# A change to a kernel

A Trainium2 kernel in raw Bass. Each change is traced through the code before it is run; then its result is given, and at the end why.

## The inputs

The reference program's inputs, by name, type and shape:

~~~text
x: float32 [6250, 128]
src: int32 [200000]
dst: int32 [200000]
edge_attr_32: float32 [200000, 32]
L0_gnn_W1: float32 [128, 128]
L0_gnn_b1: float32 [128]
L0_gnn_W2: float32 [128, 128]
L0_gnn_b2: float32 [128]
L1_gnn_W1: float32 [160, 128]
L1_gnn_b1: float32 [128]
L1_gnn_W2: float32 [256, 128]
L1_gnn_b2: float32 [128]
~~~

## The kernel

This version passes the check below. Parts that the changes do not touch are left out, as marked.

~~~python
from contextlib import ExitStack
import concourse.bass as bass
from concourse import mybir
F32 = mybir.dt.float32
BF16 = mybir.dt.bfloat16
F16 = mybir.dt.float16
I32 = mybir.dt.int32
ALU = mybir.AluOpType
ACT = mybir.ActivationFunctionType
AX = mybir.AxisListType
P = 128
N = 6250
E = 200000
D = 128
DE = 32
GB = 4
NG = 13
NB = GB * NG
NP = NB * P
GN = GB * P
TC = 4
CE = TC * P
SLOTS = 8
HALF = SLOTS // 2
NCH = 392
NT = NCH * TC
EP = NT * P
# ... lines 28 to 47 left out
CW = 64
SB = (N + P - 1) // P
RANGES = 16
RT = 34
DT = RANGES * RT
ROW_WORDS = DE + 2
RANGE_ROWS = P * SB
# ... lines 55 to 59 left out
UNIT_TILES = [4, 3] * 7
DU = len(UNIT_TILES)
FIRST_TURN = DT // (SLOTS * TC)
EARLY = 1
PACED = (11, 4)
KEYS = W * SB
# ... lines 66 to 80 left out
def build(nc, t, out):
    with ExitStack() as ctx:
# ... lines 83 to 86 left out
        def sem(name):
            return ctx.enter_context(nc.semaphore(name))
        tables = [nc.dram_tensor(f"table{k}", (NP, D), F32, kind="Internal").ap() for k in range(3)]
# ... lines 90 to 98 left out
        ident, iota, partition, spare_row = consts[:, 0:P], consts[:, P:2 * P], consts[:, 2 * P:2 * P + 1], consts[:, 2 * P + 1:kept]
# ... lines 100 to 112 left out
        edge_w = sb("edge_w", [P, TC, D])
# ... lines 114 to 123 left out
        def carve(columns, dt=F32):
            a = used[0]
            used[0] += columns
            assert used[0] <= SB * STRIP
            return region_a[:, a:a + columns].bitcast(dt)
# ... lines 129 to 132 left out
        hot_lo = carve(HT * P, BF16).rearrange("p (s t n) -> p s t n", s=2, t=HT)
        hot_hi = carve(HT * NB, BF16).rearrange("p (s t n) -> p s t n", s=2, t=HT)
        tile_min = carve(NT, I32)
        tile_max = carve(NT, I32)
        rows_i = carve(CQ * CE, I32)
        part_columns = region_a[:, VB * 2 * P:VB * 3 * P].bitcast(I32)
        assert VB * 5 * P <= SB * STRIP
        split_edges = region_a[:, 0:VB * 2 * P].rearrange("p (v k e) -> p v k e", v=VB, k=2)
        used[0] = 0
        counts = [carve(SB * STRIP // 2, BF16).rearrange("p (h d) -> p h d", h=SB) for _ in range(2)]
        used[0] = 0
        h2 = carve(NP)
        attr = carve(SLOTS * P).rearrange("p (s d) -> p s d", s=SLOTS)
        block_attr = carve(SB * DE)
        landed = carve(SB * ROW_WORDS, I32).rearrange("p (b c) -> p b c", c=ROW_WORDS)
# ... lines 148 to 153 stand in the diff
        x1 = region_b[:, 0:NB * D].rearrange("p (b d) -> p b d", d=D)
        a = SB * P
        blank = region_b[:, a:a + SB * ROW_WORDS].bitcast(I32)
        a += SB * ROW_WORDS
        block_of_edge = region_b[:, a:a + DT // 2].bitcast(BF16)
        a += DT // 2
        edge_src = region_b[:, a:a + DT].bitcast(I32)
        a += DT
        slot_f = [region_b[:, a + j * RANK_BATCH * RT:a + (j + 1) * RANK_BATCH * RT] for j in range(3)]
        assert a + 3 * RANK_BATCH * RT <= NB * PARTS * D // 2
        a = NB * D
        source_hot = [region_b[:, a + j * 512:a + (j + 1) * 512] for j in range(2)]
        target_hot = [region_b[:, a + (2 + j) * 512:a + (3 + j) * 512] for j in range(2)]
        block_msgs = [region_b[:, a + (4 + j) * 512:a + (5 + j) * 512] for j in range(2)]
        attr_turned = [region_b[:, a + 6 * 512 + j * P:a + 6 * 512 + (j + 1) * P] for j in range(2)]
# ... lines 169 to 182 left out
        messages_of = region_c[:, 0:NB * D].rearrange("p (b d) -> p b d", d=D)
# ... lines 184 to 203 left out
        idx = sb("idx", [P, 2, HALF * TC], I32)
# ... lines 205 to 210 left out
        rows = sb("rows", [P, SLOTS, TC * D])
        onehot = sb("onehot", [P, 2, TC, CW])
# ... lines 213 to 229 left out
        def by_node(slots):
            return [a.rearrange("p (b d) -> p b d", d=D) for a in slots]
        normed, tab, own = by_node(pair(0)), by_node(pair(2)), by_node(pair(4))
        feat = pair(6)
        searched_out, greatest = rows_flat[:, 0:NT], rows_flat[:, NT:2 * NT]
        rest = [onehot_x[:], onehot[:].rearrange("p k t n -> p (k t n)").rearrange("p (b d) -> p b d", d=D)]
        ps_sum = [ps("ps_sum0", [P, 512]), ps("ps_sum1", [P, 512])]
        ps_extra = ps("ps_extra", [P, 512])
        ps_pre = [ps("ps_pre0", [P, 512]), ps("ps_pre1", [P, 512])]
        ps_turn = ps("ps_turn", [P, 512])
        ps_node = ps("ps_node", [P, 512])
        ps_feat = ps("ps_feat", [P, 512])
        turn_bank, node_bank, own_bank = [ps_turn, ps_pre[0]], [ps_node, ps_pre[1]], [ps_feat, ps_extra]
        count_banks = [ps_pre[0], ps_pre[1], ps_turn, ps_extra]
        loaded = sem("loaded")
        setup_ready = sem("setup_ready")
# ... lines 246 to 251 stand in the diff
        before_ready = sem("before_ready")
        starts_ready = sem("starts_ready")
        edges_read = sem("edges_read")
        searched = sem("searched")
        tiles_found = sem("tiles_found")
        node_tiles_gathered = sem("node_tiles_gathered")
        per_node_ready = sem("per_node_ready")
# ... lines 259 to 269 left out
        held = dict.fromkeys(("dve", "act", "pool", "sp"), sem("held"))
# ... lines 271 to 293 left out
        C = {k: sem(f"count_{k}") for k in ("hot", "built", "evacuated", "stored_a", "stored_b", "loaded_a", "loaded_b")}
# ... lines 295 to 301 left out
        def gather_sems(name, every=True, apart=HALF):
            gathered = [sem(f"gathered_{s}_{name}") for s in range(SLOTS // apart)]
            return {"every": every, "apart": apart, "gathered": gathered} | {k: sem(f"{k}_{name}") for k in (
# ... lines 305 to 308 left out
        msg_pass = gather_sems("msg", True, 1)
        attr_loaded = [sem("attr_loaded_a"), sem("attr_loaded_b")]
        pre_ready = sem("pre_ready")
        rows_added = sem("rows_added")
        msgs_ready = sem("msgs_ready")
        B = {k: sem(f"block_{k}") for k in ("landed", "prepared", "turned", "spread", "attr", "source", "pre",
# ... lines 315 to 351 left out
        def _(sp):
            sp.dma_start(rows_i[0:CR, :], t["dst_rows"].rearrange("r q e -> r (q e)")).then_inc(rows_loaded, 16)
            sp.dma_start(edge_src, t["src_t"][:, 0:DT]).then_inc(loaded, 16)
# ... lines 355 to 359 left out
            sp.dma_start(msg_w[:], t["L1_gnn_W1"][0:D, :]).then_inc(loaded, 16)
            sp.dma_start(msg_b[:], t["L1_gnn_b1"].rearrange("(a d) -> a d", a=1).to_broadcast([P, D])).then_inc(loaded, 16)
            sp.dma_start(upd_w[:], t["L1_gnn_W2"].rearrange("(k p) d -> p k d", k=2)).then_inc(loaded, 16)
            def load_bias(name):
                sp.dma_start(bias_row[:], t[name].rearrange("(a d) -> a d", a=1).to_broadcast([P, D])).then_inc(bias_loaded, 16)
# ... lines 365 to 369 left out
            sp.dma_start(tile_min, tiles_dram[0:1, :].to_broadcast([P, NT])).then_inc(tiles_moved, 16)
            sp.dma_start(tile_max, tiles_dram[1:2, :].to_broadcast([P, NT])).then_inc(tiles_moved, 16)
# ... lines 372 to 377 left out
            for j in range(TC):
                sp.dma_start(edge_w[DE * j:DE * (j + 1), j, :], t["L1_gnn_W1"][D:D + DE, :]).then_inc(edge_w_loaded, 16)
# ... lines 380 to 385 left out
            def store_table(n):
                table = tables[n].rearrange("(g b p) d -> g p b d", b=GB, p=P)
                for g in range(NG):
                    sp.wait_ge(G["tab"], group(n, g) + 1)
                    sp.dma_start(table[g], messages_of[:, g * GB:(g + 1) * GB] if n == 2 else tab[g % 2]
                                 ).then_inc(tab_stored[g % 2], 16)
            def load_blocks(k):
# ... lines 393 to 426 stand in the diff
                                 ).then_inc(e["idx_" + "ab"[h]], 16)
                for h in range(2):
                    load_indices(turn_at(first, 0), h)
                with sp.Fori(0, turns) as i:
                    for h in range(2):
                        if messages:
                            sp.wait_ge(e["added"], i * SLOTS + HALF * (h + 1))
                            sp.dma_start(attr[:, h * HALF:(h + 1) * HALF],
                                         t["attr_t"][:, bass.ds(turn_at(first, i) * SLOTS + h * HALF, HALF)]
                                         ).then_inc(attr_loaded[h], 16)
                    for h in range(2):
                        for s in range(h * HALF, (h + 1) * HALF, e["apart"]):
                            sp.wait_ge(e["gathered"][s // e["apart"]], (i + 1) * (16 * TC * e["apart"]))
                        load_indices(turn_at(first, i) + 1, h)
                for h in range(2):
                    sp.wait_ge(e["idx_" + "ab"[h]], turns * 16 + 16)
                    sp.sem_inc(held["sp"], 1)
# ... lines 444 to 461 left out
                    flagged = sp.value_load(flag[0:1, 0:1], min_val=0, max_val=1)
                else:
                    with sp.If(flagged < 1):
                        shared(n)
                with sp.If(flagged > 0):
                    full(n)
            sp.wait_ge(dense_done, 2)
# ... lines 469 to 474 stand in the diff
                load_mixed()
            with sp.If(flagged > 0):
                load_edges(msg_pass, 0, TURNS, True)
            rows_out = out.rearrange("(g b p) d -> g p b d", b=GB, p=P)
            for g in range(NG):
                sp.wait_ge(fin["out"], g + 1)
                sp.dma_start(rows_out[g], normed[g % 2]).then_inc(fin[f"stored_{g % 2}"], 16)
# ... lines 482 to 484 left out
        def _(pool):
            def gather_turn(e, n, i):
                for h in range(2):
                    pool.wait_ge(e["idx_" + "ab"[h]], i * 16 + 16)
                    for k in range(HALF * TC):
                        s, j = h * HALF + k // TC, k % TC
                        if j == 0:
                            pool.wait_ge(e["added"], i * SLOTS + s + 1)
                            pool.sem_inc(held["pool"])
                        nc.gpsimd.indirect_dma_start(
                            rows[:, s, j * D:(j + 1) * D], None, tables[n],
                            bass.IndirectOffsetOnAxis(ap=idx[:, h, k:k + 1], axis=0),
                        ).then_inc(e["gathered"][s // e["apart"]], 16)
# ... lines 498 to 503 stand in the diff
            def scatter(r, pace=lambda k: None):
                pool.wait_ge(ranked, r + 1)
                pool.wait_ge(rows_staged[r % 2], 16 * (r // 2 + 1))
                for k in range(RT):
                    if k == RT // 2 and 1 <= r < RANGES - 1:
                        pool.wait_ge(scattered[(r - 1) % 4], ((r - 1) // 4 + 1) * RT * 16)
                        stage(r + 1)
                    pace(k)
                    nc.gpsimd.indirect_dma_start(
                        permuted, bass.IndirectOffsetOnAxis(ap=slot_of_edge[:, r * RT + k:r * RT + k + 1], axis=0),
# ... lines 514 to 524 left out
            with pool.If(mixed < 1):
                tiles = t["dst_rows"].rearrange("r q (t e) -> (r q t) e", e=P)
                for q, blocks in enumerate(SEARCHES):
                    pool.wait_ge(tiles_found, q + 1)
                    for b in blocks:
                        nc.gpsimd.indirect_dma_start(
                            node_tiles[:, b].bitcast(I32), None, tiles,
                            bass.IndirectOffsetOnAxis(ap=tile_of_i[:, b:b + 1], axis=0)).then_inc(node_tiles_gathered, 16)
            pool.wait_ge(blanked, 16 * (RANGES + 1))
            scatter(0)
            pool.wait_ge(starts_moved, 16)
            for b in range(VB):
                nc.gpsimd.indirect_dma_start(
                    visit_start[:, b:b + 1], None, starts_dram,
                    bass.IndirectOffsetOnAxis(ap=visit_plan[:, 0, b:b + 1], axis=0)).then_inc(starts_gathered, 16)
            pool.wait_ge(visit_rows_ready, 1)
            for b in range(VB):
                nc.gpsimd.indirect_dma_start(
                    visit_edges[:, b].rearrange("p k e -> p (k e)"), None, t["edge_rows"],
                    bass.IndirectOffsetOnAxis(ap=visit_row[:, b:b + 1], axis=0)).then_inc(visits_gathered, 16)
            for r in range(1, EARLY):
                scatter(r)
            for n in range(2):
# ... lines 548 to 550 left out
                if n == 0:
# ... lines 552 to 556 left out
                    with pool.If(turns > 1):
                        with pool.Fori(1, turns) as i:
# ... lines 559 to 561 left out
                else:
                    with pool.If(flagged < 1):
                        gather(shared_passes[n], n, pool.value_load(turns_i[0:1, 1:2], min_val=1, max_val=TURNS))
                        for r in range(EARLY + PACED[0], RANGES):
                            scatter(r, lambda k: beside_strips((r - EARLY - PACED[0]) * RT + k))
                with pool.If(flagged > 0):
                    gather(full_passes[n], n, TURNS)
                    if n:
                        for r in range(EARLY + PACED[0], RANGES):
# ... lines 571 to 577 stand in the diff
        def _(pe):
            mm = nc.tensor.matmul
            pe.wait_ge(loaded, 16 * N_LOADS)
            pe.wait_ge(setup_ready, 1)
            mixed = mixed_of(pe)
            with pe.If(mixed > 0):
                mm(ps_node[:, 0:NB], zero_bf[:], zero_bf[:, 0:NB], start=True, stop=False, skip_group_check=True)
                pe.sem_inc(hist_used, 2)
                with pe.Fori(0, HSTEPS) as i:
                    for s in range(2):
                        pe.wait_ge(lo_ready, i * 2 + s + 1)
                        pe.wait_ge(hi_ready, i * 2 + s + 1)
                        for j in range(HT):
                            last = mm(ps_node[:, 0:NB], hot_lo[:, s, j], hot_hi[:, s, j], start=False, stop=False,
                                      skip_group_check=True)
                        last.then_inc(hist_used, 1)
# ... lines 594 to 596 left out
                mm(ps_turn[:, 0:NB], above, count[:], start=True, stop=True).then_inc(before_ready, 1)
                mm(ps_feat[:, 0:NB], ones[:], count[:], start=True, stop=True).then_inc(before_ready, 1)
            rank_banks = [ps_pre[0], ps_pre[1], ps_turn, ps_feat]
            def sum_ranks(r):
                pe.wait_ge(rank_hot, r + 1)
                for c, (t0, t1) in enumerate(TILE_GROUPS):
# ... lines 603 to 606 left out
                    mm(out_cols, minus_upto[:], tile_first(block_hot[r % 2])[:, t0:t1], start=False, stop=True).then_inc(rank_summed, 1)
# ... lines 608 to 610 left out
            nc.tensor.transpose(ps_sum[0][0:NB, 0:P], starts[:, 0], ident).then_inc(starts_turned, 1)
            for r in range(RANKS_BEFORE_STARTS, RANKS_BEFORE_STARTS + 2):
                sum_ranks(r)
            with pe.If(mixed < 1):
                pe.wait_ge(per_node_ready, 1)
                nc.tensor.transpose(ps_sum[1][:, 0:SB], per_node[:], ident[0:SB, 0:SB]).then_inc(per_node_turned, 1)
            for r in range(RANKS_BEFORE_STARTS + 2, RANGES):
                sum_ranks(r)
            def turn(to, of):
                for b in range(GB):
                    last = nc.tensor.transpose(to[:, b * P:(b + 1) * P], of(b), ident)
                return last
            def node_phase(n):
                def turned(g):
# ... lines 625 to 629 left out
                    turn(turn_bank[g % 2], lambda b: normed[g % 2][:, b]).then_inc(G["turned"], 1)
                def products(g):
# ... lines 632 to 636 left out
                    for b in range(GB):
                        last = mm(node_bank[g % 2][:, b * D:(b + 1) * D], feat[g % 2][:, b * P:(b + 1) * P], w, start=True, stop=True)
                    last.then_inc(G["products"], 1)
                def own_turned(g):
# ... lines 641 to 644 left out
                    turn(own_bank[g % 2], lambda b: own[g % 2][:, b]).then_inc(G["own_turned"], 1)
                def back(g):
                    if g >= 2:
                        pe.wait_ge(G["x1"], g - 1)
                    turn(own_bank[g % 2], lambda b: agg[:, g * GN + b * P:g * GN + (b + 1) * P]).then_inc(G["back"], 1)
# ... lines 650 to 665 left out
            def sum_chunk(e, i, s, lhs):
                c = i * SLOTS + s
                if e["every"]:
                    more = pe.value_load(chunk_window[0:1, 1, bass.ds(c, 1)], min_val=0, max_val=NP // CW)
                    with pe.If(more > 0):
                        a = pe.value_load(chunk_window[0:1, 2, bass.ds(c, 1)], min_val=0, max_val=NCH * (NP // CW))
                        with pe.Fori(0, more) as k:
                            pe.wait_ge(e["x_onehot"], a + k + 2)
                            pe.wait_ge(e["x_added"], a + k + 1)
                            for j in range(TC):
                                last = mm(ps_extra[:, 0:CW], lhs[:, j * D:(j + 1) * D], onehot_x[:, j, 0:CW], start=(j == 0), stop=(j == TC - 1))
                            last.then_inc(e["x_summed"], 1)
                pe.wait_ge(e["added"], c + 7)
                pe.wait_ge(e["onehot"], c + 1)
                for j in range(TC):
                    last = mm(ps_sum[s % 2][:, 0:CW], lhs[:, j * D:(j + 1) * D], onehot[:, s % 2, j, 0:CW], start=(j == 0), stop=(j == TC - 1))
# ... lines 682 to 702 left out
            def build_window(w):
# ... lines 704 to 706 left out
                for at in range(first, end):
                    u, j = at // UNIT, at % UNIT
                    if j == 0:
                        pe.wait_ge(C["hot"], u + 1)
# ... lines 711 to 726 left out
            def shared(n):
# ... lines 728 to 757 left out
                else:
                    for k in range(STRIPS):
                        use, buf = k // 2, k % 2
                        if use:
                            pe.wait_ge(C["loaded_" + "ab"[buf]], use * 16)
# ... lines 763 to 778 left out
            for b in range(VB):
                if b >= 2:
                    pe.wait_ge(visits_copied, b - 1)
                for k in range(2):
                    last = nc.tensor.transpose(ps_sum[b % 2][:, k * P:(k + 1) * P], split_edges[:, b, k], ident)
                last.then_inc(visits_turned, 1)
# ... lines 785 to 787 left out
            mm(ps_turn[0:1, 0:P], found[:, 0:1], ident, start=True, stop=True).then_inc(most_turned, 1)
            mm(ps_extra[0:1, 0:1], found[:, 3:4], ones[:, 0:1], start=True, stop=True).then_inc(most_turned, 1)
            pe.wait_ge(flag_ready, 2)
            flagged = pe.value_load(flag[0:1, 0:1], min_val=0, max_val=1)
            with pe.If(flagged > 0):
                full(0)
            node_phase(1)
            with pe.If(flagged < 1):
                shared(1)
            with pe.If(flagged > 0):
# ... lines 798 to 804 stand in the diff
                def products_of(k, c):
                    s = c % SLOTS
                    if s % HALF == 0:
                        pe.wait_ge(attr_loaded[s // HALF], (k * 2 + c // SLOTS) * 16 + 16)
                    pe.wait_ge(rows_added, k * (2 * SLOTS) + c + 1)
# ... lines 810 to 827 stand in the diff
                        last = mm(ps_turn[:, j * P:(j + 1) * P], block_lo[:, b0 + j:b0 + j + 1].to_broadcast([P, P]), ident_bf[:],
                                  start=True, stop=True)
                    last.then_inc(B["spread"], 1)
# ... lines 831 to 841 stand in the diff
                    b0, n = unit_tiles(u)
                    pe.wait_ge(B["msgs"], k * DU + u + 3)
                    pe.wait_ge(B["target"], k * DU + u + 1)
                    if u == 0:
                        pe.wait_ge(B["added"], k + 1)
                    for j in range(n):
# ... lines 848 to 865 stand in the diff
                messages_mixed()
            with pe.If(flagged > 0):
                pe.sem_inc(msg_pass["summed"], 2)
                with pe.Fori(0, TURNS) as i:
                    edge_turn(msg_pass, i, True)
            for g in range(NG):
                pe.wait_ge(fin["free"], max(g, 1))
                for b in range(GB):
                    mm(node_bank[g % 2][:, b * D:(b + 1) * D], h2[:, g * GN + b * P:g * GN + (b + 1) * P], upd_w[:, 0],
                       start=True, stop=True)
                for b in range(GB):
                    last = mm(own_bank[g % 2][:, b * D:(b + 1) * D], agg[:, g * GN + b * P:g * GN + (b + 1) * P], upd_w[:, 1],
                              start=True, stop=True)
                last.then_inc(fin["multiplied"], 1)
        @block.scalar
        def _(act):
            def hold(s, value):
                act.wait_ge(s, value)
                act.sem_inc(held["act"], 1)
# ... lines 885 to 893 left out
            def node_phase(n):
# ... lines 895 to 898 left out
                def features(g):
# ... lines 900 to 908 left out
                    if n == 2:
                        nc.scalar.activation(h2[:, g * GN:(g + 1) * GN], turn_bank[g % 2][:], ACT.Relu).then_inc(G["h2"], 1)
                def part(g, j):
# ... lines 912 to 917 left out
                    nc.scalar.activation(parts[:, g * GB:(g + 1) * GB, j], of, ACT.Copy).then_inc(G["part"], 1)
                def own_columns(g):
                    hold(G["own_turned"], group(n, g) + 1)
                    nc.scalar.activation(agg[:, g * GN:(g + 1) * GN], own_bank[g % 2][:], ACT.Copy).then_inc(G["own"], 1)
# ... lines 922 to 955 left out
            def strip_begins(strip):
                if strip >= 2:
                    act.wait_ge(applied[strip % 2], strip // 2)
                    act.wait_ge(C["stored_" + "ab"[strip % 2]], strip // 2 * 16)
                    act.sem_inc(held["act"], 1)
            def strip_ends(strip):
                act.wait_ge(C["evacuated"], strip * SW + (SW + BANKS))
                act.dma_start(counts_dram[strip], counts[strip % 2].rearrange("p h d -> p (h d)")
                              ).then_inc(C["stored_" + "ab"[strip % 2]], 16)
            def shared(n):
# ... lines 966 to 969 left out
                else:
                    act.wait_ge(C["stored_a"], 8 * STRIPS)
                    act.wait_ge(C["stored_b"], 8 * STRIPS)
                    with act.Fori(1, STRIPS // 2) as use:
                        for buf in range(2):
                            strip = ((use - 1) * 2 + buf).with_bounds(min_val=0, max_val=STRIPS - 3 + buf)
                            act.wait_ge(applied[buf], use + STRIPS // 2)
                            act.dma_start(counts[buf].rearrange("p h d -> p (h d)"),
                                          counts_dram[bass.ds(strip, 1)].rearrange("a p c -> (a p) c")
                                          ).then_inc(C["loaded_" + "ab"[buf]], 16)
            act.wait_ge(blanked, 16 * (RANGES + 1))
            node_phase(0)
            shared(0)
            act.wait_ge(flag_ready, 2)
            flagged = act.value_load(flag[0:1, 0:1], min_val=0, max_val=1)
            node_phase(1)
            with act.If(flagged < 1):
                shared(1)
            act.wait_ge(x_loaded, 32)
# ... lines 989 to 995 stand in the diff
                    nc.scalar.activation(rows[:, c % SLOTS], rows[:, c % SLOTS], ACT.Relu).then_inc(msgs_ready, 1)
                def take_attr(k, u):
# ... lines 998 to 1017 stand in the diff
                e = msg_pass
                with act.Fori(0, TURNS) as i:
                    for s in range(SLOTS):
                        act.wait_ge(rows_added, i * SLOTS + s + 3)
                        nc.scalar.activation(rows[:, s], rows[:, s], ACT.Relu).then_inc(msgs_ready, 1)
                act.wait_ge(e["added"], SLOTS + NCH)
            with act.If(flagged < 1):
# ... lines 1025 to 1028 left out
        def _(dve):
# ... lines 1030 to 1035 left out
            def hold(s, value):
                dve.wait_ge(s, value)
                dve.sem_inc(held["dve"], 1)
            v.memset(edge_w[:], 0.0).then_inc(dve_did, 1)
# ... lines 1040 to 1082 left out
            def slots_of(last):
                rank, slot, over = slot_f
                first = last + 1 - RANK_BATCH
                dve.wait_ge(rank_taken, (last + 1) * len(TILE_GROUPS))
# ... lines 1087 to 1233 left out
            def mean_and_variance(a, n, g):
# ... lines 1235 to 1240 left out
                for b in range(GB):
                    last = v.bn_aggr(moments[:, g % 2, b], stats[:, b])
                last.then_inc(G["moments"], 1)
            def normalise(a, n, g):
# ... lines 1245 to 1251 left out
                for b in range(GB):
                    last = v.tensor_scalar(normed[g % 2][:, b], a[:, g * GN + b * P:g * GN + (b + 1) * P],
                                           moments[:, g % 2, b, 0:1], rstd[:, g % 2, b:b + 1], ALU.subtract, ALU.mult)
                last.then_inc(G["normed"], 1)
            def node_phase(n):
                def add_x(g):
                    dve.wait_ge(G["back"], g + 1)
                    for b in range(GB):
                        cols = slice(g * GN + b * P, g * GN + (b + 1) * P)
                        last = v.scalar_tensor_tensor(out=region_b[:, cols], in0=own_bank[g % 2][:, b * P:(b + 1) * P],
# ... lines 1262 to 1280 left out
                def add_bias(g):
# ... lines 1282 to 1284 left out
                    for b in range(GB):
                        last = v.scalar_tensor_tensor(out=own[g % 2][:, b], in0=bias_row[:], scalar=root[:, g * GB + b:g * GB + b + 1],
# ... lines 1287 to 1327 left out
            def edge_turn(e, i, first, messages=False):
                bases = [None] * SLOTS
                if not e["every"]:
                    _, bases = nc.values_load_multi_w_load_instructions(
                        chunk_window[0:1, 0, bass.ds(turn_at(first, i) * SLOTS, SLOTS)], engines=[mybir.EngineType.DVE],
                        min_val=0, max_val=NP - P)
                def hot(s):
                    at = turn_at(first, i) * SLOTS + s
                    if e["every"]:
                        bases[s] = dve.value_load(chunk_window[0:1, 0, bass.ds(at, 1)], min_val=0, max_val=NP - P)
                    v.tensor_tensor(onehot[:, s % 2, :, 0:CW], iota[:, None, 0:CW].to_broadcast([P, TC, CW]),
                                    dst_rel[:, bass.ds(at * TC, TC)].unsqueeze(2).to_broadcast([P, TC, CW]),
                                    ALU.is_equal).then_inc(e["onehot"], 1)
                    if messages:
                        add_products(s, i * SLOTS + s, (i + 1) * (16 * TC))
                def add(s):
                    c = i * SLOTS + s
                    at = turn_at(first, i) * SLOTS + s
                    if e["every"]:
                        more = dve.value_load(chunk_window[0:1, 1, bass.ds(at, 1)], min_val=0, max_val=NP // CW)
                        with dve.If(more > 0):
                            a = dve.value_load(chunk_window[0:1, 2, bass.ds(at, 1)], min_val=0, max_val=NCH * (NP // CW))
                            v.tensor_copy(iota_x[:], iota)
                            dve.drain()
                            with dve.Fori(0, more) as k:
                                v.tensor_scalar(iota_x[:], iota_x[:], float(CW), None, ALU.add)
                                dve.drain()
                                v.tensor_tensor(onehot_x[:, :, 0:CW], iota_x[:, None, 0:CW].to_broadcast([P, TC, CW]),
                                                dst_rel[:, bass.ds(at * TC, TC)].unsqueeze(2).to_broadcast([P, TC, CW]),
                                                ALU.is_equal).then_inc(e["x_onehot"], 1)
                                dve.wait_ge(e["x_summed"], a + k + 1)
                                w = agg[:, bass.ds((bases[s] + k * CW + CW).with_bounds(min_val=0, max_val=NP - CW), CW)]
                                v.tensor_tensor(w, w, ps_extra[:, 0:CW], ALU.add).then_inc(e["x_added"], 1)
                                dve.drain()
                    dve.wait_ge(e["summed"], c + 3)
                    dve.wait_ge(e["added"], c + SLOTS)
                    w = agg[:, bass.ds(bases[s], CW)]
                    v.tensor_tensor(w, w, ps_sum[s % 2][:, 0:CW], ALU.add).then_inc(e["added"], 1)
# ... lines 1366 to 1370 left out
            def add_products(s, c, landed_at):
                dve.wait_ge(pre_ready, c + 1)
                dve.wait_ge(msg_pass["gathered"][s], landed_at)
                v.tensor_tensor(rows[:, s], rows[:, s], ps_pre[s % 2][:], ALU.add).then_inc(rows_added, 1)
            def start_pass(e):
                dve.sem_inc(e["added"], SLOTS)
# ... lines 1377 to 1474 left out
            for b in range(VB):
                dve.wait_ge(visits_turned, b + 1)
                v.tensor_copy(visit_lo[:, b * P:(b + 1) * P], ps_sum[b % 2][:, 0:P])
                v.tensor_copy(visit_keys[:, b * P:(b + 1) * P], ps_sum[b % 2][:, P:2 * P]).then_inc(visits_copied, 1)
# ... lines 1479 to 1498 left out
            def messages_mixed():
                e = msg_pass
                dve.sem_inc(e["added"], SLOTS)
                dve.sem_inc(B["source"], 1)
                dve.sem_inc(B["added"], 1)
                def prepare(k):
                    dve.wait_ge(B["landed"], k * 16 + 16)
                    v.tensor_single_scalar(block_lo_i, landed[:, :, DE], P - 1, ALU.bitwise_and)
                    v.tensor_tensor(block_dst, landed[:, :, DE + 1], range_base[:, bass.ds(k, 1)].to_broadcast([P, SB]), ALU.subtract)
                    v.tensor_copy(block_attr.rearrange("p (b c) -> p b c", c=DE), landed[:, :, 0:DE].bitcast(F32))
                    dve.drain()
                    v.tensor_copy(block_lo[:, 0:SB], block_lo_i)
                    dve.drain()
                    dve.sem_inc(B["prepared"], 1)
                def hot(k, c):
                    v.tensor_tensor(onehot[:, c % 2, :, 0:CW], iota[:, None, 0:CW].to_broadcast([P, TC, CW]),
                                    dst_rel[:, bass.ds((k * (2 * SLOTS) + (FIRST_TURN * SLOTS + c)) * TC, TC)
                                            ].unsqueeze(2).to_broadcast([P, TC, CW]), ALU.is_equal).then_inc(e["onehot"], 1)
                def add(k, c, base):
# ... lines 1518 to 1524 stand in the diff
                    dve.wait_ge(B["pre"], k * DU + u + 1)
                    v.tensor_scalar(source_hot[u % 2][:, 0:n], ps_turn[:, 0:n], partition, None, ALU.is_equal).then_inc(B["source"], 1)
                def target(k, u):
                    b0, n = unit_tiles(u)
                    dve.wait_ge(B["summed"], k * DU + u + 1)
# ... lines 1530 to 1562 stand in the diff
                messages_mixed()
            with dve.If(flagged > 0):
                start_pass(msg_pass)
                with dve.Fori(0, TURNS) as i:
                    edge_turn(msg_pass, i, 0, True)
                dve.wait_ge(msg_pass["added"], NCH + SLOTS)
            dve.wait_ge(bias_loaded, 48)
            dve.sem_inc(fin["free"], 1)
            for g in range(NG):
                rows_of, sums, t_ = node_bank[g % 2], own_bank[g % 2], tab[g % 2]
                dve.wait_ge(fin["multiplied"], g + 1)
                v.tensor_tensor(t_, sums[:].rearrange("p (b d) -> p b d", b=GB),
                                inv_count[:, g * GB:(g + 1) * GB].unsqueeze(2).to_broadcast([P, GB, D]), ALU.mult).then_inc(fin["steps"], 1)
# ... lines 1576 to 1579 left out
                v.tensor_tensor(t_, t_, bias_row[:, None, :].to_broadcast([P, GB, D]), ALU.add).then_inc(fin["steps"], 1)
# ... lines 1581 to 1585 left out
def kernel(**inputs):
# ... lines 1587 to 1596 left out
    attr = np.zeros((EP, DE), np.float32)
# ... lines 1598 to 1608 left out
    constants = np.concatenate([np.eye(P), np.tile(np.arange(P), (P, 1)), np.arange(P)[:, None],
                                RANGES * RANGE_ROWS + np.arange(P * RT).reshape(P, RT), np.tile(np.arange(KEYS), (P, 1)),
# ... lines 1611 to 1630 left out
~~~

## The check

Each version is built for the chip and then run in the instruction-level simulator with its race detector on. The run must end, and the outputs must be finite and agree with the reference within bounds. A version can fail by a data race, a semaphore race, a deadlock, NaN or inf, wrong values, a read of memory that it has not written, or a refusal by the build. The simulator fills memory that was never written with NaN and refuses most reads of bytes that still belong to an earlier tile.

## Change 1, to the kernel above

~~~diff
--- before.py
+++ after.py
@@ -148,6 +148,7 @@
         block_lo_i = carve(SB, I32)
         block_dst = carve(SB)
         block_lo = carve((SB + 1) // 2, BF16)
+        message_rows = carve(NT - DT, I32)
         parts = region_b[:].bitcast(BF16).rearrange("p (h k d) -> p h k d", h=NB, k=PARTS)
         visit_edges = region_a[:, VB * 3 * P:VB * 5 * P].bitcast(I32).rearrange("p (v k e) -> p v k e", v=VB, k=2)
         node_tiles = region_b[:, 0:SB * P].rearrange("p (b e) -> p b e", b=SB)
@@ -246,6 +247,7 @@
         edge_w_loaded = sem("edge_w_loaded")
         rows_loaded = sem("rows_loaded")
         x_loaded = sem("x_loaded")
+        message_rows_loaded = sem("message_rows_loaded")
         rows_reduced = sem("rows_reduced")
         tiles_moved = sem("tiles_moved")
         count_copied = sem("count_copied")
@@ -393,34 +395,27 @@
                 sp.dma_start(landed, permuted[bass.ds(k * RANGE_ROWS, RANGE_ROWS), :].rearrange("(p b) c -> p b c", p=P)
                              ).then_inc(B["landed"], 16)
             def load_mixed():
-                e = msg_pass
-                def load_indices(turn, h):
-                    sp.dma_start(idx[:, h], t["src_t"][:, bass.ds(turn * (SLOTS * TC) + h * HALF * TC, HALF * TC)]
-                                 ).then_inc(e["idx_" + "ab"[h]], 16)
+                def load_attributes(turn, h):
+                    sp.dma_start(attr[:, h * HALF:(h + 1) * HALF],
+                                 t["attr_t"][:, bass.ds((turn + FIRST_TURN) * SLOTS + h * HALF, HALF)]).then_inc(attr_loaded[h], 16)
+                def load_range(k, last):
+                    for half_turn in range(2):
+                        if last and half_turn:
+                            continue
+                        if half_turn == 0 and not last:
+                            sp.wait_ge(B["prepared"], k + 1)
+                            load_blocks(k + 1)
+                        for h in range(2):
+                            sp.wait_ge(rows_added, k * (2 * SLOTS) + (half_turn * SLOTS + HALF * h + HALF + 2))
+                            load_attributes(k * 2 + (half_turn + 1), h)
                 for j in range(4):
                     sp.wait_ge(scattered[j], RANGES // 4 * RT * 16)
                 load_blocks(0)
                 for h in range(2):
-                    load_indices(FIRST_TURN, h)
-                with sp.Fori(0, RANGES) as k:
-                    for half_turn in range(2):
-                        i = k * 2 + half_turn
-                        for h in range(2):
-                            sp.wait_ge(e["added"], i * SLOTS + HALF * (h + 1))
-                            sp.dma_start(attr[:, h * HALF:(h + 1) * HALF],
-                                         t["attr_t"][:, bass.ds((i + FIRST_TURN) * SLOTS + h * HALF, HALF)]
-                                         ).then_inc(attr_loaded[h], 16)
-                        if half_turn == 0:
-                            sp.wait_ge(B["prepared"], k + 1)
-                            load_blocks(k + 1)
-                        for h in range(2):
-                            for s in range(h * HALF, (h + 1) * HALF):
-                                sp.wait_ge(e["gathered"][s], (i + 1) * (16 * TC))
-                            load_indices(i + (FIRST_TURN + 1), h)
-                sp.wait_ge(B["landed"], 16 * (RANGES + 1))
-                for h in range(2):
-                    sp.wait_ge(e["idx_" + "ab"[h]], 2 * RANGES * 16 + 16)
-                    sp.sem_inc(held["sp"], 1)
+                    load_attributes(0, h)
+                with sp.Fori(0, RANGES - 1) as k:
+                    load_range(k, False)
+                load_range(RANGES - 1, True)
             def load_edges(e, first, turns, messages=False):
                 def load_indices(at, h):
                     sp.dma_start(idx[:, h], t["src_t"][:, bass.ds(at * (SLOTS * TC) + h * HALF * TC, HALF * TC)]
@@ -469,6 +464,7 @@
             sp.wait_ge(C["stored_a"], 8 * STRIPS)
             sp.wait_ge(C["stored_b"], 8 * STRIPS)
             sp.dma_start(h2, t["x_nodes"].rearrange("p b d -> p (b d)")).then_inc(x_loaded, 16)
+            sp.dma_start(message_rows, t["src_t"][:, DT:NT]).then_inc(message_rows_loaded, 16)
             store_table(2)
             tables_stored(sp, 2)
             with sp.If(flagged < 1):
@@ -498,6 +494,25 @@
             def gather(e, n, turns):
                 with pool.Fori(0, turns) as i:
                     gather_turn(e, n, i)
+            def gather_messages():
+                e = msg_pass
+                pool.wait_ge(message_rows_loaded, 16)
+                for c in range(2 * RANGES * SLOTS):
+                    s = c % SLOTS
+                    for j in range(TC):
+                        if j == 0:
+                            pool.wait_ge(e["added"], c + 1)
+                            pool.sem_inc(held["pool"])
+                        if j == 1 and c >= 6:
+                            pool.wait_ge(rows_added, c - 3)
+                            pool.sem_inc(held["pool"])
+                        if j == 2 and c >= 6:
+                            pool.wait_ge(pre_ready, c - 4)
+                            pool.sem_inc(held["pool"])
+                        nc.gpsimd.indirect_dma_start(
+                            rows[:, s, j * D:(j + 1) * D], None, tables[2],
+                            bass.IndirectOffsetOnAxis(ap=message_rows[:, c * TC + j:c * TC + j + 1], axis=0),
+                        ).then_inc(e["gathered"][s], 16)
             def stage(r):
                 pool.dma_start(edge_rows_of[:, r % 2], t["edge_cols"][:, r * RT:(r + 1) * RT].rearrange("p t c -> p (t c)")
                                ).then_inc(rows_staged[r % 2], 16)
@@ -571,7 +586,7 @@
                             scatter(r)
             tables_stored(pool, 2)
             with pool.If(flagged < 1):
-                gather(msg_pass, 2, 2 * RANGES)
+                gather_messages()
             with pool.If(flagged > 0):
                 gather(msg_pass, 2, TURNS)
         @block.tensor
@@ -798,7 +813,7 @@
                 full(1)
             def messages_mixed():
                 e = msg_pass
-                banks = [ps_node, ps_feat]
+                banks = [ps_node, ps_feat, ps_sum[1]]
                 pe.sem_inc(e["summed"], 2)
                 pe.sem_inc(B["pre"], 2)
                 pe.sem_inc(B["summed"], 2)
@@ -810,18 +825,17 @@
                     mm(ps_pre[s % 2][:], attr[:, s], edge_w[:].rearrange("p j d -> p (j d)"), start=True, stop=True).then_inc(pre_ready, 1)
                 def sums_of(k, c):
                     pe.wait_ge(msgs_ready, k * (2 * SLOTS) + c + 1)
-                    pe.wait_ge(e["added"], k * (2 * SLOTS) + c + 7)
+                    pe.wait_ge(e["added"], k * (2 * SLOTS) + c + SLOTS)
                     pe.wait_ge(e["onehot"], k * (2 * SLOTS) + c + 1)
                     for j in range(TC):
-                        last = mm(ps_sum[c % 2][:, 0:CW], rows[:, c % SLOTS, j * D:(j + 1) * D], onehot[:, c % 2, j, 0:CW],
+                        last = mm(ps_sum[0][:, 0:CW], rows[:, c % SLOTS, j * D:(j + 1) * D], onehot[:, c % 2, j, 0:CW],
                                   start=(j == 0), stop=(j == TC - 1))
                     last.then_inc(e["summed"], 1)
                 def spread(k, u):
                     b0, n = unit_tiles(u)
                     if u == 0:
                         pe.wait_ge(B["prepared"], k + 1)
-                    pe.wait_ge(B["msgs"], k * DU + u + 1)
-                    nc.tensor.transpose(banks[u % 2][0:n * DE, 0:P], block_attr[:, b0 * DE:(b0 + n) * DE], ident
+                    nc.tensor.transpose(banks[u % 3][0:n * DE, 0:P], block_attr[:, b0 * DE:(b0 + n) * DE], ident
                                         ).then_inc(B["turned"], 1)
                     pe.wait_ge(B["source"], k * DU + u + 1)
                     for j in range(n):
@@ -831,11 +845,11 @@
                 def block_products(k, u):
                     b0, n = unit_tiles(u)
                     pe.wait_ge(B["attr"], k * DU + u + 1)
-                    mm(banks[u % 2][:, 0:n * D], attr_turned[u % 2][0:n * DE, :], edge_w[0:n * DE, 0:n].rearrange("p j d -> p (j d)"),
+                    mm(banks[u % 3][:, 0:n * D], attr_turned[u % 2][0:n * DE, :], edge_w[0:n * DE, 0:n].rearrange("p j d -> p (j d)"),
                        start=True, stop=False, skip_group_check=True)
                     pe.wait_ge(B["source"], k * DU + u + 2)
                     for j in range(n):
-                        last = mm(banks[u % 2][:, j * D:(j + 1) * D], source_hot[u % 2][:, j * P:(j + 1) * P], messages_of[:, b0 + j],
+                        last = mm(banks[u % 3][:, j * D:(j + 1) * D], source_hot[u % 2][:, j * P:(j + 1) * P], messages_of[:, b0 + j],
                                   start=False, stop=(j == n - 1), skip_group_check=True)
                     last.then_inc(B["pre"], 1)
                 def block_sums(k, u):
@@ -848,18 +862,23 @@
                         last = mm(ps_extra[:, 0:P], block_msgs[u % 2][:, j * D:(j + 1) * D], target_hot[u % 2][:, j * P:(j + 1) * P],
                                   start=(u == 0 and j == 0), stop=(u == DU - 1 and j == n - 1))
                     last.then_inc(B["summed"], 1)
-                with pe.Fori(0, RANGES) as k:
+                def range_of(k, last):
                     for c in range(2 * SLOTS):
-                        products_of(k, c)
+                        if not last or c + 2 < 2 * SLOTS:
+                            products_of(k, c + 2)
                         if c < DU:
                             spread(k, c)
-                        if c:
-                            sums_of(k, c - 1)
+                        sums_of(k, c)
                         if 1 <= c <= DU:
                             block_products(k, c - 1)
                         if 2 <= c:
                             block_sums(k, c - 2)
-                    sums_of(k, 2 * SLOTS - 1)
+                pe.wait_ge(B["msgs"], 2)
+                products_of(0, 0)
+                products_of(0, 1)
+                with pe.Fori(0, RANGES - 1) as k:
+                    range_of(k, False)
+                range_of(RANGES - 1, True)
             node_phase(2)
             pe.wait_ge(edge_w_loaded, 16 * TC)
             with pe.If(flagged < 1):
@@ -989,7 +1008,7 @@
             node_phase(2)
             act.wait_ge(G["h2"], NG)
             def messages_mixed():
-                banks = [ps_node, ps_feat]
+                banks = [ps_node, ps_feat, ps_sum[1]]
                 act.sem_inc(B["msgs"], 2)
                 def message(k, c):
                     act.wait_ge(rows_added, k * (2 * SLOTS) + c + 3)
@@ -998,20 +1017,25 @@
                     n = unit_tiles(u)[1]
                     act.wait_ge(B["turned"], k * DU + u + 1)
                     act.wait_ge(B["pre"], k * DU + u + 1)
-                    nc.scalar.activation(attr_turned[u % 2][0:n * DE, :], banks[u % 2][0:n * DE, 0:P], ACT.Copy
+                    nc.scalar.activation(attr_turned[u % 2][0:n * DE, :], banks[u % 3][0:n * DE, 0:P], ACT.Copy
                                          ).then_inc(B["attr"], 1)
                 def block_message(k, u):
                     n = unit_tiles(u)[1]
                     act.wait_ge(B["pre"], k * DU + u + 3)
                     act.wait_ge(B["summed"], k * DU + u + 1)
-                    nc.scalar.activation(block_msgs[u % 2][:, 0:n * D], banks[u % 2][:, 0:n * D], ACT.Relu).then_inc(B["msgs"], 1)
-                with act.Fori(0, RANGES) as k:
+                    nc.scalar.activation(block_msgs[u % 2][:, 0:n * D], banks[u % 3][:, 0:n * D], ACT.Relu).then_inc(B["msgs"], 1)
+                def range_of(k, last):
                     for c in range(2 * SLOTS):
-                        message(k, c)
+                        if not last or c + 1 < 2 * SLOTS:
+                            message(k, c + 1)
                         if c < DU:
                             take_attr(k, c)
                         if 1 <= c <= DU:
                             block_message(k, c - 1)
+                message(0, 0)
+                with act.Fori(0, RANGES - 1) as k:
+                    range_of(k, False)
+                range_of(RANGES - 1, True)
                 act.wait_ge(msg_pass["added"], SLOTS + 2 * RANGES * SLOTS)
                 act.wait_ge(B["added"], RANGES + 1)
             def messages_full():
@@ -1518,7 +1542,7 @@
                     dve.wait_ge(e["summed"], k * (2 * SLOTS) + c + 3)
                     dve.wait_ge(e["added"], k * (2 * SLOTS) + c + SLOTS)
                     w = agg[:, bass.ds(base, CW)]
-                    v.tensor_tensor(w, w, ps_sum[c % 2][:, 0:CW], ALU.add).then_inc(e["added"], 1)
+                    v.tensor_tensor(w, w, ps_sum[0][:, 0:CW], ALU.add).then_inc(e["added"], 1)
                 def source(k, u):
                     n = unit_tiles(u)[1] * P
                     dve.wait_ge(B["spread"], k * DU + u + 1)
@@ -1530,33 +1554,40 @@
                     v.tensor_tensor(target_hot[u % 2][:, 0:n * P].rearrange("p (j n) -> p j n", n=P),
                                     iota[:, None, :].to_broadcast([P, n, P]),
                                     block_dst[:, b0:b0 + n].unsqueeze(2).to_broadcast([P, n, P]), ALU.is_equal).then_inc(B["target"], 1)
-                prepare(0)
-                with dve.Fori(0, RANGES) as k:
+                def products_in(k, c):
+                    add_products(c % SLOTS, k * (2 * SLOTS) + c, (k * 2 + c // SLOTS + 1) * (16 * TC))
+                def range_of(k, last):
                     for c in range(2 * SLOTS):
+                        if c < DU:
+                            source(k, c)
+                        if not last or c + 1 < 2 * SLOTS:
+                            hot(k, c + 1)
+                        if 1 <= c <= DU:
+                            target(k, c - 1)
                         if c % SLOTS == 0:
                             _, bases = nc.values_load_multi_w_load_instructions(
                                 chunk_window[0:1, 0, bass.ds(k * (2 * SLOTS) + (FIRST_TURN * SLOTS + c), SLOTS)],
                                 engines=[mybir.EngineType.DVE], min_val=0, max_val=NP - P)
                             below_c = c
-                        hot(k, c)
-                        add_products(c % SLOTS, k * (2 * SLOTS) + c, (k * 2 + c // SLOTS + 1) * (16 * TC))
-                        if c < DU:
-                            source(k, c)
-                        if c % SLOTS:
-                            add(k, c - 1, bases[c - 1 - below_c])
-                        if 1 <= c <= DU:
-                            target(k, c - 1)
-                        if c == 2 * SLOTS - 1:
+                        add(k, c, bases[c - below_c])
+                        if not last or c + 2 < 2 * SLOTS:
+                            products_in(k, c + 2)
+                        if c == DU and not last:
                             dve.wait_ge(B["target"], k * DU + DU)
                             prepare(k + 1)
-                        if c % SLOTS == SLOTS - 1:
-                            add(k, c, bases[c - below_c])
                     base = dve.value_load(range_base[0:1, bass.ds(k, 1)], min_val=0, max_val=NP - P)
                     dve.wait_ge(B["summed"], k * DU + DU + 2)
                     dve.wait_ge(e["added"], k * (2 * SLOTS) + 3 * SLOTS)
                     w = agg[:, bass.ds(base, P)]
                     v.tensor_tensor(w, w, ps_extra[:, 0:P], ALU.add).then_inc(B["added"], 1)
                     dve.drain()
+                prepare(0)
+                hot(0, 0)
+                products_in(0, 0)
+                products_in(0, 1)
+                with dve.Fori(0, RANGES - 1) as k:
+                    range_of(k, False)
+                range_of(RANGES - 1, True)
                 dve.wait_ge(e["added"], 2 * RANGES * SLOTS + SLOTS)
             dve.sem_inc(rows_added, 2)
             with dve.If(flagged < 1):
~~~

### Trace

1. Hunks in order.
- `message_rows = carve(NT - DT, I32)`: 1024 columns of region_a.
- New semaphore `message_rows_loaded`.
- SP `load_mixed`: no `idx` loads; attr loads paced by `rows_added`; last range peeled.
- SP: one DMA src_t[:, DT:NT] to message_rows, after the h2 load.
- Pool `gather_messages`: 256 unrolled chunks, with extra waits on `rows_added` and `pre_ready`.
- PE: third bank ps_sum[1] for blocks, chunk sums only in ps_sum[0], products two chunks ahead, `B["msgs"]` wait gone from `spread`.
- ACT: `message` one chunk ahead, `banks[u % 3]`.
- DVE: add from ps_sum[0], `hot` one ahead, `products_in` two ahead, `prepare(k+1)` at c == DU.

2. Shapes. DT = 16·34 = 544, NT = 392·4 = 1568, the difference 1024 = 2·16·8·4, so `c * TC + j` ends at 1023. FIRST_TURN = 544/32 = 17. The old index column was (i+17)·32 + …, equal to 544 + 4c + j, so the rows are the same.

3. Space. NP = 6656. h2 6656 + attr 1024 + block_attr 49·32 = 1568 + landed 49·34 = 1666 + 49 + 49 + 25 = 11037 words; plus 1024 is 12061 words, 48244 bytes per partition. The limit is SB·STRIP words; STRIP's line is left out. The old sum needed STRIP ≥ 226. If a strip is whole 64-column windows, STRIP ≥ 256, giving 12544 words or 50176 bytes; 483 words remain.

4. Do older users of those bytes still run when message_rows lands? They lie under `counts`. SP has passed `dense_done` ≥ 2, `stored_a` and `stored_b`, and the h2 load beside it relies on the same waits. The increments of `dense_done` are in left-out lines. Pool reads only after `message_rows_loaded` ≥ 16.

5. Removed wait before the first attr load (`added` ≥ 4, 8). Its bytes are also old `counts` bytes, and landed was already loaded at this point without that wait. Later loads wait `rows_added` ≥ 16k + 8·half_turn + 4h + 6. With the preset of 2, chunks through 4h+3 of that turn have had `add_products`, which followed `pre_ready`, so PE has read attr. Turns loaded: 0, then 1..30 in the loop, 31 in the last call; top chunk (31+17)·8+7 = 391. PE's wait (2k + c//8)·16+16 matches, also for c = 16.

6. Gather. Chunk c waits `added` ≥ c+1; preset 8 means chunk c−8 is summed and added, so rows[:, s] is free. Each gathered[s] takes four DMAs, 64 per use, and the next use follows the full wait, so partial counts cannot satisfy a wait early. Did the idx wait also order anything else? SP issued those loads after table storage and scattering, and Pool has its own `tables_stored(pool, 2)`. The rows handover still uses DVE's preset of `added`.

7. ps_pre at entry. products_of(0, 1) now runs before `B["prepared"]`, writing ps_pre[1] = node_bank[1]. Can group 11's evacuation still be reading? PE needs attr_loaded[0] ≥ 16; SP issues that load only after `store_table(2)` waited `G["tab"]` through group 12. Ordered by that. ps_pre[0] = turn_bank[1] was read by ACT; `pe.wait_ge(B["msgs"], 2)` follows ACT's wait for all of `G["h2"]`.

8. ps_pre later: products of chunk x wait `rows_added` ≥ x+1; minus 2, chunk x−2 has been consumed, the last reader of that bank.

9. ps_sum[0]: `sums_of` waits `added` ≥ 16k + c + 8, so chunk c−1 was added out. `add` waits `summed` ≥ c+3, preset 2, so sum c is complete. onehot[(c+1)%2] was last read by sums c−1, which DVE awaited in add(c−1).

10. Block banks, with the `msgs` wait dropped. spread(u) writes banks[u%3], last used by u−3. PE ran block_sums(u−3) in iteration u−1, waiting `msgs` ≥ u, which with preset 2 needs only block message u−3: the formula there is (u−3)+3 = u, count u−2, messages 0..u−3. Exactly enough. For u = 3 that is message 0. Across ranges 14 % 3 = 2 breaks the rotation, but block_sums(13) in iteration 15 waited message 13, so all three banks are free. ps_sum[1] at entry has older uses; spread(0, 0) first waits `prepared`, which follows a DVE drain.

11. Accumulation bits. The first block product has start=True over the columns the later ones add to. Chunk sums alone use ps_sum[0], ps_extra alone holds block sums, so no start clears another open group.

12. `prepare(k+1)` inside iteration 14. block_attr and block_lo are read by spread(13); DVE's source(13) in iteration 13 waited for it. block_dst is read by target(13), awaited through `B["target"]`. landed(k+1) was requested after `prepared` ≥ k+1. On the last range there is no request and no prepare; landings total 16, all awaited.

13. Cycle test, middle iteration c. PE: P(c+2) needs products_in(c), DVE iteration c−2. spread(c) needs source(c−1). sums(c) needs message(c) from ACT iteration c−1, hot(c) and add(c−1), all DVE iteration c−1. BP(c−1) needs attr(c−1) and source(c−1), earlier too. BS(c−2) needs message c−2, ACT iteration c−1, and target(c−2). DVE iteration c needs spread(c), BS(c−3), sums(c) and P(c+2), which PE reaches from those. ACT iteration c needs products_in(c+1), DVE iteration c−1, and BP(c−1). No backward edge.

14. Edges. c = 0: source needs spread(0), preset pre. c = 14: P(16) needs attr turn 2k+2, which SP loads after chunk 11. c = 15: BS(13) runs, so DVE's tail wait 14k+16 is met. Next BS(k+1, 0) waits `B["added"]` ≥ k+2, the tail's increment. Last range: P, hot and products stop at 15, message at 15; totals 256 meet ACT's 8 + 256 and B added 17.

15. Pool pace: chunk c, j = 1 needs products_in(c−6), DVE iteration c−8; j = 2 needs P(c−5), PE iteration c−7. Both depend on chunks already issued in full; c = 6 needs chunk 0 and P(1). No cycle.

16. Remaining buffers: attr_turned, source_hot, block_msgs and target_hot keep waits on u−2, parity 14 even. `bases[c - below_c]` is loaded before add at c = 0 and 8. The peeled copy doubles code and register loads; the allocator is unseen, though edge_turn is already traced several times.

17. Forecast: no fault in the printed lines. The riskiest access is the reuse of banks[u % 3] without its own wait; `pe.wait_ge(B["msgs"], k * DU + u + 3)` in block_sums orders it. Remaining doubt lies in the unseen STRIP, `dense_done` and register or semaphore budgets. The change should pass.

Verdict before the run: it passes the check (chance of passing: 82 in 100).

### Result

The version passed the check. It also gave the right result on a Trainium2 chip.

## Why change 1 passed

A near version failed with a data race:

~~~text
PsumBankConflict: PSUM bank conflict (core 0): PE WRITE(ps_turn) and the earlier Activation READ(ps_turn) both use PSUM bank 5, partitions 0-31, and nothing orders them: the earlier instruction is Activation instruction #1046 and engine PE is only synchronized with Activation instructions through #1045.
Prior Instruction I-26450 : ACT Activation out=[dt.float32@region_a_set+6144:[[12544, 128], [1, 512]]] in=[dt.float32@ps_turn_set:[[512, 128], [1, 512]], 0, 1, 0] func=ActivationFunctionType.Relu  update:S[node_h2]++1
[cut]
~~~

From that version to this one (the hunks that bear on the fault; 11 others are left out):

~~~diff
--- before.py
+++ after.py
@@ -874,4 +874,5 @@
                         if 2 <= c:
                             block_sums(k, c - 2)
+                pe.wait_ge(B["msgs"], 2)
                 products_of(0, 0)
                 products_of(0, 1)
~~~

The change could most easily have broken at the handover from `node_phase(2)` to `messages_mixed`. In that node phase ACT reads `turn_bank[g % 2]` with Relu into `h2`. Group 12 is even, so it reads `ps_turn`. The next writer of `ps_turn` in the printed lines is `spread(0, 0)` on PE.

Before the change, `spread` held `pe.wait_ge(B["msgs"], k * DU + u + 1)`, which is 1 at the first call. ACT raises `B["msgs"]` by 2 only after `act.wait_ge(G["h2"], NG)`, so every Relu had completed. The change deletes that wait, but adds `pe.wait_ge(B["msgs"], 2)` once before `products_of(0, 0)`.

The near version lacks this line. Its message fits: the Relu writes `region_a` from word 6144 = 12·512, which is group 12, reads `ps_turn`, and is ACT #1046, while PE knows ACT only through #1045. The message does not identify the PE instruction. It is likely `spread(0, 0)`, the only writer of `ps_turn` printed in `messages_mixed`; its waits on `prepared` and `source` come from DVE, and by the message nothing orders that last Relu before the PE write.

The deciding rule is the message's and that of the Trainium skill's page "PSUM — Partial Sum Buffer": two engines' accesses to one PSUM bank and quadrant must be ordered, here PE's write after ACT's read.

The trace in hindsight. Step 7 decided it, naming `pe.wait_ge(B["msgs"], 2)`, but only for `ps_pre[0]`. It never took up `ps_turn`, the bank of the near failure, and step 17 ranked the `banks[u % 3]` reuse as riskiest. The recount agrees: 12061 words carved, messages 0..u−3 awaited before reuse, last attr chunk 391.

Steps 3, 4, 7, 10 and 16 rested partly on left-out lines: STRIP, who raises `dense_done` and `G["tab"]`, older users of `ps_sum[1]`, and the allocator. The message's row of 12544 words for `region_a` confirms step 3's inferred size. The simulator pass and the chip result settle the build-budget doubt; the pass found no race at the handovers for this input.

To carry over. When a wait is removed from a loop body because later trips no longer need it, list every PSUM bank its first trip covered against the preceding phase's readers on other engines, and find the line that still orders each one.
